# A change to a kernel

A Trainium2 kernel in raw Bass. Each change is traced through the code before it is run; then its result is given, and at the end why.

## The inputs

From the reference program:

~~~python
kernel_name = 'mk_seq_postln_d1_jaxref_r8_f9eae1'
_drawn_inputs = setup_inputs
def setup_inputs(seed: int=0):
    np.random.seed(seed)
    _w = jnp.asarray
    def _L0_attn_setup():
        import jax, jax.numpy as jnp
        import numpy as np
        import math
        B, S, HID = (2, 500, 128)
        H, W, STRIDE = (16, 64, 32)
        D = HID // H
        key = jax.random.key(seed)
        ks = jax.random.split(key, 10)
        std = 0.02
        inp = {'hidden_states': jax.random.normal(ks[0], (B, S, HID), dtype=jnp.float32), 'Wq': jax.random.normal(ks[1], (HID, HID), dtype=jnp.float32) * std, 'bq': jnp.zeros((HID,), dtype=jnp.float32), 'Wk': jax.random.normal(ks[2], (HID, HID), dtype=jnp.float32) * std, 'bk': jnp.zeros((HID,), dtype=jnp.float32), 'Wv': jax.random.normal(ks[3], (HID, HID), dtype=jnp.float32) * std, 'bv': jnp.zeros((HID,), dtype=jnp.float32), 'Wo': jax.random.normal(ks[4], (HID, HID), dtype=jnp.float32) * std, 'bo': jnp.zeros((HID,), dtype=jnp.float32), 'pos_bias': jax.random.normal(ks[5], (H, W, W), dtype=jnp.float32) * std}
        return inp
    _L0_attn_in = _L0_attn_setup()
    def _L0_ffn_setup():
        import jax, jax.numpy as jnp
        import numpy as np
        TOP_K = 2
        key = jax.random.key(seed)
        k0, k1, k2, k3, k4 = jax.random.split(key, 5)
        B, S, D, H, E = (4, 256, 128, 256, 8)
        x = jax.random.normal(k0, (B, S, D), dtype=jnp.float32)
        router_w = jax.random.normal(k1, (E, D), dtype=jnp.float32) * D ** (-0.5)
        w_gate = jax.random.normal(k2, (E, D, H), dtype=jnp.float32) * D ** (-0.5)
        w_up = jax.random.normal(k3, (E, D, H), dtype=jnp.float32) * D ** (-0.5)
        w_down = jax.random.normal(k4, (E, H, D), dtype=jnp.float32) * H ** (-0.5)
        return {'x': x, 'router_w': router_w, 'w_gate': w_gate, 'w_up': w_up, 'w_down': w_down}
    _L0_ffn_in = _L0_ffn_setup()
    _d = {'L0_attn_hidden_states': _L0_attn_in['hidden_states'], 'L0_attn_Wq': _L0_attn_in['Wq'], 'L0_attn_bq': _L0_attn_in['bq'], 'L0_attn_Wk': _L0_attn_in['Wk'], 'L0_attn_bk': _L0_attn_in['bk'], 'L0_attn_Wv': _L0_attn_in['Wv'], 'L0_attn_bv': _L0_attn_in['bv'], 'L0_attn_Wo': _L0_attn_in['Wo'], 'L0_attn_bo': _L0_attn_in['bo'], 'L0_attn_pos_bias': _L0_attn_in['pos_bias'], 'L0_ffn_router_w': _L0_ffn_in['router_w'], 'L0_ffn_w_gate': _L0_ffn_in['w_gate'], 'L0_ffn_w_up': _L0_ffn_in['w_up'], 'L0_ffn_w_down': _L0_ffn_in['w_down']}
    _x0 = _d['L0_attn_hidden_states']
    _d['L0_attn_hidden_states'] = jax.random.normal(jax.random.fold_in(jax.random.key(seed), 1), (32, 256, 128), dtype=_x0.dtype)
    del _x0
    return _d
def setup_inputs(seed=0):
    import zlib
    import numpy as np
    out = dict(_drawn_inputs(seed))
    spreads = {'L0_attn_bq': (0.0, 0.8),
     'L0_attn_bk': (0.0, 2.0),
     'L0_attn_bv': (0.0, 0.1),
     'L0_attn_bo': (0.0, 0.1)}
    factors = {'L0_attn_Wq': 7.716, 'L0_attn_Wk': 7.525, 'L0_attn_pos_bias': 26.638}
    for name, (base, spread) in spreads.items():
        noise = np.random.default_rng([zlib.crc32(name.encode()), seed]).standard_normal(out[name].shape)
        drawn = base * np.exp(spread * noise) if base else spread * noise
        out[name] = jnp.asarray(drawn.astype(out[name].dtype))
    for name, factor in factors.items():
        out[name] = (out[name] * factor).astype(out[name].dtype)
    return out
~~~

## The kernel

This version passes the check below. Parts that the changes do not touch are left out, as marked.

~~~python
from contextlib import ExitStack
import concourse.bass as bass
from concourse import mybir
F32 = mybir.dt.float32
F32R = mybir.dt.float32r
F16 = mybir.dt.float16
BF16 = mybir.dt.bfloat16
U32 = mybir.dt.uint32
I32 = mybir.dt.int32
ALU = mybir.AluOpType
ACT = mybir.ActivationFunctionType
AX_X = mybir.AxisListType.X
P = 128
B, S, DM = 32, 256, 128
H, W, STRIDE = 16, 64, 32
D = DM // H
E, HID = 8, 256
EPS = 1e-5
EULER = 2.718281828459045
SCALE = 1.0 / float(D) ** 0.5
STEPS = B // 2
TOK = 2 * S
TT = TOK // P
CHUNKS = B * S // TOK
N_TOK = B * S
TOP = 2
ROW = DM + 2
REGION = N_TOK + TOK
FULL = TOP * N_TOK // TOK
SPARE = E - 1
SLOT_CHUNKS = FULL + SPARE
AHEAD = 4
G = 4
C = 4
UNITS = [(0, 64), (128, 192), (256, 320), (384, 448), (32, 96), (288, 352), (160, 416)]
NU = len(UNITS)
SHARES = [(1.0, 0.5), (0.5, 0.5), (0.5, 1.0 / 3.0), (2.0 / 3.0, 1.0)]
TURNS = NU + 2
def share(first_token):
    w = (first_token % S) // STRIDE
    return 0 if w == 0 else 3 if w == 6 else 2 if w == 5 else 1
def place(j, g):
    return 4 * g + j
def build(nc, x, wq, bq, wk, bk, wv, bv, wo, bo, bias, bias_t, rw_t, wg, wu, wd, out):
    x1_dram = nc.dram_tensor("x1_dram", (B * S, DM), F32, kind="Internal").ap()
    scratch = nc.dram_tensor("scratch", (2, 2, 4, C, D * G, TOK), F16, kind="Internal").ap()
    slots = nc.dram_tensor("slots", (E * REGION + SPARE * TOK, ROW), F32, kind="Internal").ap()
    results = nc.dram_tensor("results", (TOP * N_TOK + (E + SPARE) * TOK, DM), F32, kind="Internal").ap()
    results_steps = results[0:TOP * N_TOK, :].rearrange("(i t p c) d -> i p t c d", t=TT, p=P, c=TOP)
    x_steps = x.rearrange("b s d -> (b s) d").rearrange("(i t p) d -> i p t d", t=TT, p=P)
    x1_steps = x1_dram.rearrange("(i t p) d -> i p t d", t=TT, p=P)
    out_steps = out.rearrange("b s d -> (b s) d").rearrange("(i t p) d -> i p t d", t=TT, p=P)
    with ExitStack() as ctx:
        def sb(name, shape, dt=F32):
            return ctx.enter_context(nc.sbuf_tensor(name, shape, dt))
        def sem(name):
            return ctx.enter_context(nc.semaphore(name))
        bank = [ctx.enter_context(nc.psum_tensor(f"bank{i}", [P, 512], F32)) for i in range(2)]
        score_ps = ctx.enter_context(nc.psum_tensor("score_ps", [P, 2, 512], F32))
        scoret_ps = ctx.enter_context(nc.psum_tensor("scoret_ps", [P, 2, 512], F32))
        o_ps = ctx.enter_context(nc.psum_tensor("o_ps", [P, 512], F32))
        ctx_ps = ctx.enter_context(nc.psum_tensor("ctx_ps", [P, 512], F32))
        ident = sb("ident", [P, P])
# ... lines 64 to 67 left out
        minus_half = sb("minus_half", [P, TT])
# ... lines 69 to 78 left out
        rows_sb = sb("rows_sb", [P, TOP, TT, ROW])
# ... lines 80 to 82 left out
        def sb(name, shape, dt=F32):
            return attention.enter_context(nc.sbuf_tensor(name, shape, dt))
# ... lines 85 to 104 left out
        x1_sb = sb("x1_sb", [P, 2, TT, P])
# ... lines 106 to 113 left out
        gate2 = sb("gate2", [P, TT, TOP])
        gsum, ginv = sb("gsum", [P, TT]), sb("ginv", [P, TT])
# ... lines 116 to 120 left out
        x1t_ps, x1t_ready, rows_made = sem("x1t_ps"), sem("x1t_ready"), sem("rows_made")
# ... lines 122 to 145 left out
        recip_done, norm_done = sem("recip_done"), sem("norm_done")
        ctx_done, ctxt_ready, wo_ps = sem("ctx_done"), sem("ctxt_ready"), sem("wo_ps")
        res_done, stats_done, mv_done = sem("res_done"), sem("stats_done"), sem("mv_done")
        ve_done, rstd_done, x1_done, x1_out = sem("ve_done"), sem("rstd_done"), sem("x1_done"), sem("x1_out")
        w_in, rw_in = sem("w_in"), sem("rw_in")
        w_high, w_low = sem("w_high"), sem("w_low")
        load_in, xt2_ps = [sem("load_in0"), sem("load_in1")], sem("xt2_ps")
        x_high, x_low, meta_taken = sem("x_high"), sem("x_low"), sem("meta_taken")
        tables, table_at, filled, made_tables = sem("tables"), sem("table_at"), sem("filled"), sem("made_tables")
        fill_made, tables_begun = sem("fill_made"), sem("tables_begun")
        gate_ps, up_ps, silu_done, h_done = sem("gate_ps"), sem("up_ps"), sem("silu_done"), sem("h_done")
        y_ps, scaled, result_out = sem("y_ps"), sem("scaled"), [sem("result_out0"), sem("result_out1")]
        final_in = [sem(f"final_in{n}") for n in range(AHEAD)]
        sum_done, acc_done = sem("sum_done"), sem("acc_done")
        stats2_done, mv2_done, ve2_done, rstd2_done, y_done, y_out = (
            sem(n) for n in ("stats2_done", "mv2_done", "ve2_done", "rstd2_done", "y_done", "y_out"))
        N_CONST = 8
        LINKS = 15
        def after(eng, semaphore, count):
            if not isinstance(count, int) or count > 0:
                eng.wait_ge(semaphore, count)
        def settle(eng):
            eng.nop(nofuse=True)
        def there(k):
            return not isinstance(k, int) or k < STEPS
        def all_steps(eng, step):
            for i in range(STEPS):
                step(i, i % 2, i == 0, i == STEPS - 1)
        def scatter(k):
            nc.gpsimd.wait_ge(chain, LINKS * (k + 1))
            settle(nc.gpsimd)
            nc.gpsimd.wait_ge(rows_made, k + 1)
            settle(nc.gpsimd)
            for c in range(TOP):
                for q in range(TT):
                    n = TT * c + q
                    nc.gpsimd.indirect_dma_start(slots, bass.IndirectOffsetOnAxis(ap=slot_at[:, n:n + 1], axis=0),
                                                 rows_sb[:, c, q, :], None).then_inc(scattered, 16)
        with nc.Block() as block:
            @block.sync
            def _(sp):
# ... lines 187 to 191 left out
                def load(k, par):
                    after(sp, xt_ps, k)
                    settle(sp)
                    after(sp, xb_ready, k - 1)
                    settle(sp)
                    sp.dma_start(x_sb[:, par, :, :], x_steps[k]).then_inc(x_in, 16)
# ... lines 198 to 226 left out
                def stacks_s(k, par):
                    after(sp, s_ready, NU * (k - 1))
                    settle(sp)
                    stacks(k, par, 0, s_stacked)
                def stacks_t(k, par):
                    after(sp, st_ready, NU * (k - 1))
                    settle(sp)
                    stacks(k, par, 1, t_stacked)
                def weights():
                    sp.dma_start(wgu_sb[:, :, 0:HID], wg.rearrange("e d h -> d e h")).then_inc(w_in, 16)
                    sp.dma_start(wgu_sb[:, :, HID:2 * HID], wu.rearrange("e d h -> d e h")).then_inc(w_in, 16)
                    sp.dma_start(wd_sb[:, :, :, :], wd.rearrange("e (n p) d -> p e n d", p=P)).then_inc(w_in, 16)
# ... lines 239 to 242 left out
                    settle(sp)
                    for a in range(2):
                        sp.dma_start(max_rows[a:a + 1, :, :], maxt_sb[:, 64 * a:64 * a + 64]).then_inc(rows_in, 16)
                def store(k, par):
                    sp.wait_ge(x1_done, k + 1)
                    settle(sp)
                    sp.dma_start(x1_steps[k], x1_sb[:, par, :, :]).then_inc(x1_out, 16)
                def step(i, par, first, last):
                    if there(i + 1):
                        stacks_t(i + 1, 1 - par)
                    if there(i + 3):
                        load(i + 3, 1 - par)
                    if not first:
                        store(i - 1, 1 - par)
                    if there(i + 2):
                        halves_out(i + 2, par)
                        stacks_s(i + 2, par)
                    if there(i + 1):
                        rows(i + 1)
# ... lines 262 to 272 left out
                for n in range(SPARE):
                    at = E * REGION + n * TOK
                    sp.dma_start(slots[at:at + TOK, :].rearrange("(t p) c -> p t c", p=P), fill[:, n, :, :]).then_inc(filled, 16)
                all_steps(sp, step)
                store(STEPS - 1, 1)
                sp.wait_ge(x1_out, 16 * STEPS)
            @block.gpsimd
            def _(pool):
                count = [0]
                def link(ins):
                    count[0] += 1
                    ins.then_inc(made, 1)
                    pool.wait_ge(made, count[0])
# ... lines 286 to 305 left out
                def split(k):
                    after(pool, scratched, 16 * 2 * C * k)
                    for n in range(2):
# ... lines 309 to 311 left out
                        pool.wait_ge(halves, 4 * k + 2 * n + 1)
                        pool.tensor_tensor(qk_hl[:, n, 1, :], qk_f[:, n, :], qk_hl[:, n, 0, :], ALU.subtract).then_inc(halves, 1)
                def norm(k, par):
                    pool.wait_ge(mv_done, k + 1)
                    settle(pool)
                    pool.tensor_scalar(ve[:, :], mean_var[:, :, 1], EPS, None, ALU.add).then_inc(ve_done, 1)
                    pool.wait_ge(ve_done, k + 1)
                    pool.tensor_tensor(rstd[:, :], ve[:, :], minus_half[:, :], ALU.pow).then_inc(rstd_done, 1)
                    pool.wait_ge(rstd_done, k + 1)
                    after(pool, x1_out, 16 * k)
                    settle(pool)
                    for t in range(TT):
                        last = pool.tensor_scalar(x1_sb[:, par, t, :], res[:, t, :], mean_var[:, t, 0:1], rstd[:, t:t + 1],
                                                  ALU.subtract, ALU.mult)
                    last.then_inc(x1_done, 1)
                def powers(k):
                    pool.wait_ge(neg_done, k + 1)
                    settle(pool)
                    pool.tensor_tensor(expo[:, :], euler[:, :], neg_top[:, :], ALU.pow).then_inc(expo_done, 1)
                def step(i, par, first, last):
                    if not first:
                        norm(i - 1, 1 - par)
                    if there(i + 1):
                        add_bias(i + 1, 1 - par)
                    if there(i + 2):
                        split(i + 2)
                    if not first:
                        powers(i - 1)
                        scatter(i - 1)
# ... lines 341 to 440 left out
            def _(dve):
# ... lines 442 to 481 left out
                def link(ins, k, n):
                    ins.then_inc(chain, 1)
                    dve.wait_ge(chain, LINKS * k + n)
                    settle(dve)
# ... lines 486 to 503 left out
                def gates(k):
# ... lines 505 to 510 left out
                    link(dve.reciprocal(ginv[:, :], gsum[:, :]), k, 10)
                    after(dve, scattered, 16 * TOP * TT * k)
                    settle(dve)
                    last = dve.tensor_tensor(rows_sb[:, :, :, DM], gate2[:, :, :].rearrange("p t c -> p c t"),
                                             ginv[:, :].unsqueeze(1).to_broadcast([P, TOP, TT]), ALU.mult)
                    if not (isinstance(k, int) and k == 0):
                        last = dve.tensor_scalar(rows_sb[:, :, :, DM + 1], rows_sb[:, :, :, DM + 1], float(TOP * TOK), None,
                                                 ALU.add)
# ... lines 519 to 760 left out
        def sb(name, shape, dt=F32):
            return ctx.enter_context(nc.sbuf_tensor(name, shape, dt))
# ... lines 763 to 776 left out
        expert_f, first_f, used, unused, spare_at, at_f = (sb(n, [P, SLOT_CHUNKS]) for n in
                                                            ("expert_f", "first_f", "used", "unused", "spare_at", "at_f"))
        expert_at, first_at = sb("expert_at", [P, SLOT_CHUNKS], I32), sb("first_at", [P, SLOT_CHUNKS], I32)
        xin = sb("xin", [P, 2, TT, ROW])
        x_hi, x_lo = sb("x_hi", [P, 2, TOK], F32R), sb("x_lo", [P, 2, TOK], F32R)
        meta = sb("meta", [P, 2, TT, 2])
        silu_sb = sb("silu_sb", [P, 2, TOK])
        h_sb = sb("h_sb", [P, 2, 2, TOK])
        scaled_sb = sb("scaled_sb", [P, 2, TT, DM])
        result_at = [sb(f"result_at{n}", [P, TT], U32) for n in range(2)]
        with nc.Block() as block:
            def table_value(eng, table, s, largest):
                at = table[0:1, s:s + 1] if isinstance(s, int) else table[0:1, bass.ds(s, 1)]
                return eng.value_load(at, min_val=0, max_val=largest)
            def all_chunks(eng, chunk):
                chunk(0, 0, 0)
                chunk(1, 1, 0)
                pairs = (SLOT_CHUNKS - 3) // 2
                with eng.Fori(1, pairs) as t:
                    chunk(2 * t, 0, t)
                    chunk(2 * t + 1, 1, t)
                for s in range(2 * pairs, SLOT_CHUNKS):
                    chunk(s, s % 2, s // 2)
            @block.sync
            def _(sp):
                sp.wait_ge(fill_made, 3)
                for e in range(0, E, 2):
                    at = sp.value_load(fill_at[0:1, e:e + 1], min_val=REGION * e, max_val=REGION * e + N_TOK)
                    sp.dma_start(slots[bass.ds(at, TOK), :].rearrange("(t p) c -> p t c", p=P),
                                 fill[:, e, :, :]).then_inc(filled, 16)
                sp.wait_ge(filled, 16 * (SPARE + E))
                sp.wait_ge(scattered, 16 * TOP * TT * STEPS)
                sp.wait_ge(tables, 1)
                def load(s, par):
                    after(sp, xt2_ps, s - 1)
                    settle(sp)
                    after(sp, meta_taken, s - 1)
                    settle(sp)
                    at = table_value(sp, first_at, s, E * REGION + (SPARE - 1) * TOK)
                    sp.dma_start(xin[:, par, :, :],
                                 slots[bass.ds(at, TOK), :].rearrange("(t p) c -> p t c", p=P)).then_inc(load_in[par], 16)
                def chunk(s, par, pair):
                    load(s, par)
                all_chunks(sp, chunk)
            @block.gpsimd
            def _(pool):
                pool.iota(region[:, :], pattern=[[REGION, E]], base=0, channel_multiplier=0,
                          allow_small_or_imprecise_dtypes=True).then_inc(table_at, 1)
                pool.iota(marks[:, :, :], pattern=[[0, E], [TOK, CHUNKS]], base=0, channel_multiplier=0,
                          allow_small_or_imprecise_dtypes=True).then_inc(table_at, 1)
                pool.iota(upto[:, :, :], pattern=[[1, E], [-1, E]], base=0, channel_multiplier=0,
                          allow_small_or_imprecise_dtypes=True).then_inc(table_at, 1)
                pool.iota(number[:, :, :], pattern=[[1, SLOT_CHUNKS], [0, E]], base=0, channel_multiplier=0,
                          allow_small_or_imprecise_dtypes=True).then_inc(table_at, 1)
                scatter(STEPS - 1)
                def chunk(s, par, pair):
                    pool.wait_ge(scaled, s + 1)
                    settle(pool)
                    for t in range(TT):
                        pool.indirect_dma_start(results, bass.IndirectOffsetOnAxis(ap=result_at[par][:, t:t + 1], axis=0),
                                                scaled_sb[:, par, t, :], None).then_inc(result_out[par], 16)
                all_chunks(pool, chunk)
                for par in range(2):
                    pool.wait_ge(result_out[par], 16 * TT * ((SLOT_CHUNKS + 1 - par) // 2))
            @block.scalar
            def _(act):
                def high(s, par):
                    act.wait_ge(xt2_ps, s + 1)
                    after(act, up_ps, 2 * (s - 1))
                    settle(act)
                    act.copy(x_hi[:, par, :], bank[par][:, :]).then_inc(x_high, 1)
                def weights_high(s, par):
                    e = table_value(act, expert_at, s, E - 1)
                    after(act, up_ps, 2 * (s - 1))
                    settle(act)
                    act.copy(wgu_hi[:, par, :], wgu_sb[:, e, :]).then_inc(w_high, 1)
                def silu(s, hh):
                    act.wait_ge(gate_ps, 2 * s + hh + 1)
                    after(act, h_done, 2 * s + hh - 1)
                    act.activation(silu_sb[:, hh, :], (score_ps, scoret_ps)[hh][:, 0, :], ACT.Silu).then_inc(silu_done, 1)
                def chunk(s, par, pair):
                    silu(s, 0)
                    if not (isinstance(s, int) and s == SLOT_CHUNKS - 1):
                        weights_high(s + 1, 1 - par)
                        high(s + 1, 1 - par)
                    silu(s, 1)
                for e in range(1, E, 2):
                    at = act.value_load(fill_at[0:1, e:e + 1], min_val=REGION * e, max_val=REGION * e + N_TOK)
                    act.dma_start(slots[bass.ds(at, TOK), :].rearrange("(t p) c -> p t c", p=P),
                                  fill[:, e, :, :]).then_inc(filled, 16)
                act.wait_ge(w_in, 48)
                act.wait_ge(tables, 1)
                weights_high(0, 0)
                high(0, 0)
                all_chunks(act, chunk)
            @block.vector
            def _(dve):
                done = [0]
                def link(ins):
                    done[0] += 1
                    ins.then_inc(made_tables, 1)
                    dve.wait_ge(made_tables, done[0])
# ... lines 879 to 908 left out
                def weights_low(s, par):
                    e = table_value(dve, expert_at, s, E - 1)
                    dve.wait_ge(w_high, s + 1)
                    after(dve, up_ps, 2 * (s - 1))
                    settle(dve)
                    dve.tensor_tensor(wgu_lo[:, par, :], wgu_sb[:, e, :], wgu_hi[:, par, :].bitcast(F32),
                                      ALU.subtract).then_inc(w_low, 1)
                def low(s, par):
                    dve.wait_ge(x_high, s + 1)
                    after(dve, up_ps, 2 * (s - 1))
                    settle(dve)
                    dve.tensor_tensor(x_lo[:, par, :], bank[par][:, :], x_hi[:, par, :].bitcast(F32),
                                      ALU.subtract).then_inc(x_low, 1)
                def hidden(s, b, hh):
                    dve.wait_ge(silu_done, 2 * s + hh + 1)
                    dve.wait_ge(up_ps, 2 * s + hh + 1)
                    after(dve, y_ps, s - 1)
                    dve.tensor_tensor(h_sb[:, b, hh, :], silu_sb[:, hh, :], (score_ps, scoret_ps)[hh][:, 1, :],
                                      ALU.mult).then_inc(h_done, 1)
                def scale(s, par, pair):
                    dve.wait_ge(y_ps, s + 1)
                    after(dve, result_out[par], 16 * TT * pair)
                    settle(dve)
                    y = (o_ps, ctx_ps)[par]
                    dve.wait_ge(meta_taken, s + 1)
                    settle(dve)
                    dve.tensor_copy(result_at[par][:, :], meta[:, par, :, 1])
                    for t in range(TT):
                        last = dve.tensor_scalar(scaled_sb[:, par, t, :], y[:, t * P:(t + 1) * P],
                                                 meta[:, par, t, 0:1], None, ALU.mult)
                    last.then_inc(scaled, 1)
                def chunk(s, par, pair):
                    after(dve, scaled, s - 1)
                    settle(dve)
                    dve.tensor_copy(meta[:, par, :, :], xin[:, par, :, DM:ROW]).then_inc(meta_taken, 1)
                    hidden(s, par, 0)
                    if not (isinstance(s, int) and s == SLOT_CHUNKS - 1):
                        weights_low(s + 1, 1 - par)
                        low(s + 1, 1 - par)
                    hidden(s, par, 1)
                    if not (isinstance(s, int) and s == 0):
                        scale(s - 1, 1 - par, pair - 1 + par)
                weights_low(0, 0)
                low(0, 0)
                all_chunks(dve, chunk)
                scale(SLOT_CHUNKS - 1, (SLOT_CHUNKS - 1) % 2, (SLOT_CHUNKS - 1) // 2)
            @block.tensor
            def _(pe):
                pe.wait_ge(w_in, 48)
                pe.wait_ge(tables, 1)
                def turn(s, par, t):
                    pe.wait_ge(load_in[par], 16 * (t + 1))
                    after(pe, x_low, s - 1)
                    for q in range(TT):
                        last = pe.transpose(bank[par][:, q * P:(q + 1) * P], xin[:, par, q, 0:DM], ident[:, :])
                    last.then_inc(xt2_ps, 1)
                def gate_up(s, par, hh):
                    after(pe, h_done, 2 * s + hh - 1)
                    if hh == 0:
                        pe.wait_ge(x_low, s + 1)
                        pe.wait_ge(w_low, s + 1)
                    for n, signal in ((0, gate_ps), (1, up_ps)):
                        cols = slice(n * HID + hh * P, n * HID + hh * P + P)
                        out_ps = (score_ps, scoret_ps)[hh][:, n, :]
                        pe.matmul(out_ps, wgu_hi[:, par, cols], x_lo[:, par, :], start=True, stop=False)
                        pe.matmul(out_ps, wgu_lo[:, par, cols], x_hi[:, par, :], start=False, stop=False)
                        pe.matmul(out_ps, wgu_hi[:, par, cols], x_hi[:, par, :], start=False, stop=True).then_inc(signal, 1)
                def down(s, par):
                    e = table_value(pe, expert_at, s, E - 1)
                    pe.wait_ge(h_done, 2 * s + 2)
                    after(pe, scaled, s - 1)
                    y = (o_ps, ctx_ps)[par]
                    for t in range(TT):
                        cols = slice(t * P, (t + 1) * P)
                        for c in range(2):
                            last = pe.matmul(y[:, cols], h_sb[:, par, c, cols], wd_sb[:, e, c, :],
                                             start=(c == 0), stop=(c == 1))
                    last.then_inc(y_ps, 1)
                def chunk(s, par, pair):
                    gate_up(s, par, 0)
                    if not (isinstance(s, int) and s == SLOT_CHUNKS - 1):
                        turn(s + 1, 1 - par, pair + par)
                    gate_up(s, par, 1)
                    if not (isinstance(s, int) and s == 0):
                        down(s - 1, 1 - par)
                turn(0, 0, 0)
                all_chunks(pe, chunk)
                down(SLOT_CHUNKS - 1, (SLOT_CHUNKS - 1) % 2)
        final_x = sb("final_x", [P, AHEAD, TT, DM])
        final_y = sb("final_y", [P, AHEAD, TT, TOP, DM])
        total_sb = sb("total_sb", [P, AHEAD, TT, DM])
        stats2, mv2 = sb("stats2", [P, TT, 6]), sb("mv2", [P, 2, TT, 2])
        ve2, rstd2 = sb("ve2", [P, TT]), sb("rstd2", [P, 2, TT])
        y_sb = sb("y_sb", [P, 2, TT, DM])
        with nc.Block() as block:
            @block.sync
            def _(sp):
                def load(k, par):
                    after(sp, acc_done, k + 1 - AHEAD)
                    sp.dma_start(final_x[:, par, :, :], x1_steps[k]).then_inc(final_in[par], 16)
                    sp.dma_start(final_y[:, par, :, :, :], results_steps[k]).then_inc(final_in[par], 16)
                for k in range(CHUNKS):
                    load(k, k % AHEAD)
            @block.gpsimd
            def _(pool):
                def choices(k, buf):
                    pool.wait_ge(final_in[buf], 32 * (k // AHEAD + 1))
                    after(pool, y_done, k + 1 - AHEAD)
                    pool.tensor_tensor(total_sb[:, buf, :, :], final_y[:, buf, :, 0, :], final_y[:, buf, :, 1, :],
                                       ALU.add).then_inc(sum_done, 1)
                choices(0, 0)
                for k in range(CHUNKS):
                    if k + 1 < CHUNKS:
                        choices(k + 1, (k + 1) % AHEAD)
                    after(pool, rstd2_done, k)
                    pool.wait_ge(mv2_done, k + 1)
                    pool.tensor_scalar(ve2[:, :], mv2[:, k % 2, :, 1], EPS, None, ALU.add).then_inc(ve2_done, 1)
                    pool.wait_ge(ve2_done, k + 1)
                    after(pool, y_done, k - 1)
                    pool.tensor_tensor(rstd2[:, k % 2, :], ve2[:, :], minus_half[:, :], ALU.pow).then_inc(rstd2_done, 1)
            @block.scalar
            def _(act):
                for k in range(CHUNKS):
                    act.wait_ge(y_done, k + 1)
                    after(act, y_out, 16 * k)
                    act.dma_start(out_steps[k], y_sb[:, k % 2, :, :]).then_inc(y_out, 16)
                act.wait_ge(y_out, 16 * CHUNKS)
            @block.vector
            def _(dve):
                def normalise_out(k, par):
                    buf = k % AHEAD
                    dve.wait_ge(rstd2_done, k + 1)
                    after(dve, y_out, 16 * (k - 1))
                    for t in range(TT):
                        last = dve.tensor_scalar(y_sb[:, par, t, :], total_sb[:, buf, t, :], mv2[:, par, t, 0:1],
                                                 rstd2[:, par, t:t + 1], ALU.subtract, ALU.mult)
                    last.then_inc(y_done, 1)
                for k in range(CHUNKS):
                    par, buf = k % 2, k % AHEAD
                    dve.wait_ge(sum_done, k + 1)
                    dve.tensor_tensor(total_sb[:, buf, :, :], total_sb[:, buf, :, :], final_x[:, buf, :, :],
                                      ALU.add).then_inc(acc_done, 1)
                    dve.wait_ge(acc_done, k + 1)
                    for t in range(TT):
                        last = dve.bn_stats(stats2[:, t, :], total_sb[:, buf, t, :])
                    last.then_inc(stats2_done, 1)
                    dve.wait_ge(stats2_done, k + 1)
                    after(dve, y_done, k - 1)
                    for t in range(TT):
                        last = dve.bn_aggr(mv2[:, par, t, :], stats2[:, t, :])
                    last.then_inc(mv2_done, 1)
                    if k:
                        normalise_out(k - 1, 1 - par)
                normalise_out(CHUNKS - 1, (CHUNKS - 1) % 2)
def kernel(**inputs):
    import numpy as np
    import concourse.bacc as bacc
# ... lines 1066 to 1075 left out
    bias = a["pos_bias"][order]
# ... lines 1077 to 1084 left out
    for name, v in arrays.items():
        v = np.ascontiguousarray(v)
        feeds[f"in_{name}"] = v
        args.append(nc.dram_tensor(f"in_{name}", v.shape, mb.dt.from_np(v.dtype), kind="ExternalInput").ap())
    args.append(nc.dram_tensor("out_0", (B, S, DM), mb.dt.float32, kind="ExternalOutput").ap())
# ... lines 1090 to 1093 left out
~~~

## The check

Each version is built for the chip and then run in the instruction-level simulator with its race detector on. The run must end, and the outputs must be finite and agree with the reference within bounds. A version can fail by a data race, a semaphore race, a deadlock, NaN or inf, wrong values, a read of memory that it has not written, or a refusal by the build. The simulator fills memory that was never written with NaN and refuses most reads of bytes that still belong to an earlier tile. The race detector takes semaphore waits and drains, with what follows from them, as order. Queue order serves between TensorE's matmuls and transposes, except in the row-tile case below; on another engine it does not order a compute instruction's write after an earlier compute instruction's read, whatever the distance. It also counts as data races, when nothing orders them, two engines on one PSUM bank and 32-partition quadrant, reads included; two matmuls from different row tiles of one tiling mode into one bank and quadrant; and two Pool instructions in which different Q7 cores both read or both write the same 16 partitions, the cores being counted from each operand's start partition. A wait on an engine's compute instruction covers its earlier compute instructions. Most reads of SBUF or PSUM bytes last written under another tensor's name are refused, padding included.

## Change 1, to the kernel above

~~~diff
--- before.py
+++ after.py
@@ -29,7 +29,8 @@
 FULL = TOP * N_TOK // TOK
 SPARE = E - 1
 SLOT_CHUNKS = FULL + SPARE
-AHEAD = 4
+AHEAD = 8
+XBUF = 4
 G = 4
 C = 4
 UNITS = [(0, 64), (128, 192), (256, 320), (384, 448), (32, 96), (288, 352), (160, 416)]
@@ -42,14 +43,12 @@
 def place(j, g):
     return 4 * g + j
 def build(nc, x, wq, bq, wk, bk, wv, bv, wo, bo, bias, bias_t, rw_t, wg, wu, wd, out):
-    x1_dram = nc.dram_tensor("x1_dram", (B * S, DM), F32, kind="Internal").ap()
     scratch = nc.dram_tensor("scratch", (2, 2, 4, C, D * G, TOK), F16, kind="Internal").ap()
     slots = nc.dram_tensor("slots", (E * REGION + SPARE * TOK, ROW), F32, kind="Internal").ap()
     results = nc.dram_tensor("results", (TOP * N_TOK + (E + SPARE) * TOK, DM), F32, kind="Internal").ap()
-    results_steps = results[0:TOP * N_TOK, :].rearrange("(i t p c) d -> i p t c d", t=TT, p=P, c=TOP)
+    results_steps = results[0:TOP * N_TOK, :].rearrange("(i p t c) d -> i p (t c d)", t=TT, p=P, c=TOP)
     x_steps = x.rearrange("b s d -> (b s) d").rearrange("(i t p) d -> i p t d", t=TT, p=P)
-    x1_steps = x1_dram.rearrange("(i t p) d -> i p t d", t=TT, p=P)
-    out_steps = out.rearrange("b s d -> (b s) d").rearrange("(i t p) d -> i p t d", t=TT, p=P)
+    out_steps = out.rearrange("b s d -> (b s) d").rearrange("(i p t) d -> i p (t d)", t=TT, p=P)
     with ExitStack() as ctx:
         def sb(name, shape, dt=F32):
             return ctx.enter_context(nc.sbuf_tensor(name, shape, dt))
@@ -146,19 +145,20 @@
         recip_done, norm_done = sem("recip_done"), sem("norm_done")
         ctx_done, ctxt_ready, wo_ps = sem("ctx_done"), sem("ctxt_ready"), sem("wo_ps")
         res_done, stats_done, mv_done = sem("res_done"), sem("stats_done"), sem("mv_done")
-        ve_done, rstd_done, x1_done, x1_out = sem("ve_done"), sem("rstd_done"), sem("x1_done"), sem("x1_out")
+        ve_done, rstd_done, x1_done = sem("ve_done"), sem("rstd_done"), sem("x1_done")
         w_in, rw_in = sem("w_in"), sem("rw_in")
         w_high, w_low = sem("w_high"), sem("w_low")
-        load_in, xt2_ps = [sem("load_in0"), sem("load_in1")], sem("xt2_ps")
+        load_in, xt2_ps = [sem(f"load_in{n}") for n in range(XBUF)], sem("xt2_ps")
         x_high, x_low, meta_taken = sem("x_high"), sem("x_low"), sem("meta_taken")
         tables, table_at, filled, made_tables = sem("tables"), sem("table_at"), sem("filled"), sem("made_tables")
         fill_made, tables_begun = sem("fill_made"), sem("tables_begun")
         gate_ps, up_ps, silu_done, h_done = sem("gate_ps"), sem("up_ps"), sem("silu_done"), sem("h_done")
         y_ps, scaled, result_out = sem("y_ps"), sem("scaled"), [sem("result_out0"), sem("result_out1")]
         final_in = [sem(f"final_in{n}") for n in range(AHEAD)]
-        sum_done, acc_done = sem("sum_done"), sem("acc_done")
-        stats2_done, mv2_done, ve2_done, rstd2_done, y_done, y_out = (
-            sem(n) for n in ("stats2_done", "mv2_done", "ve2_done", "rstd2_done", "y_done", "y_out"))
+        sum_done, shift2_done = sem("sum_done"), sem("shift2_done")
+        stats2_done, mv2_done, ve2_done, rstd2_done, y_done = (
+            sem(n) for n in ("stats2_done", "mv2_done", "ve2_done", "rstd2_done", "y_done"))
+        y_out = [sem(f"y_out{n}") for n in range(4)]
         N_CONST = 8
         LINKS = 15
         def after(eng, semaphore, count):
@@ -243,17 +243,11 @@
                     settle(sp)
                     for a in range(2):
                         sp.dma_start(max_rows[a:a + 1, :, :], maxt_sb[:, 64 * a:64 * a + 64]).then_inc(rows_in, 16)
-                def store(k, par):
-                    sp.wait_ge(x1_done, k + 1)
-                    settle(sp)
-                    sp.dma_start(x1_steps[k], x1_sb[:, par, :, :]).then_inc(x1_out, 16)
                 def step(i, par, first, last):
                     if there(i + 1):
                         stacks_t(i + 1, 1 - par)
                     if there(i + 3):
                         load(i + 3, 1 - par)
-                    if not first:
-                        store(i - 1, 1 - par)
                     if there(i + 2):
                         halves_out(i + 2, par)
                         stacks_s(i + 2, par)
@@ -274,8 +268,6 @@
                     at = E * REGION + n * TOK
                     sp.dma_start(slots[at:at + TOK, :].rearrange("(t p) c -> p t c", p=P), fill[:, n, :, :]).then_inc(filled, 16)
                 all_steps(sp, step)
-                store(STEPS - 1, 1)
-                sp.wait_ge(x1_out, 16 * STEPS)
             @block.gpsimd
             def _(pool):
                 count = [0]
@@ -318,7 +310,7 @@
                     pool.wait_ge(ve_done, k + 1)
                     pool.tensor_tensor(rstd[:, :], ve[:, :], minus_half[:, :], ALU.pow).then_inc(rstd_done, 1)
                     pool.wait_ge(rstd_done, k + 1)
-                    after(pool, x1_out, 16 * k)
+                    after(pool, rows_made, k - 1)
                     settle(pool)
                     for t in range(TT):
                         last = pool.tensor_scalar(x1_sb[:, par, t, :], res[:, t, :], mean_var[:, t, 0:1], rstd[:, t:t + 1],
@@ -511,8 +503,10 @@
                     link(dve.reciprocal(ginv[:, :], gsum[:, :]), k, 10)
                     after(dve, scattered, 16 * TOP * TT * k)
                     settle(dve)
-                    last = dve.tensor_tensor(rows_sb[:, :, :, DM], gate2[:, :, :].rearrange("p t c -> p c t"),
-                                             ginv[:, :].unsqueeze(1).to_broadcast([P, TOP, TT]), ALU.mult)
+                    last = dve.scalar_tensor_tensor(out=rows_sb[:, :, :, DM], in0=gate2[:, :, :].rearrange("p t c -> p c t"),
+                                                    scalar=float(TOP),
+                                                    in1=ginv[:, :].unsqueeze(1).to_broadcast([P, TOP, TT]),
+                                                    op0=ALU.mult, op1=ALU.mult)
                     if not (isinstance(k, int) and k == 0):
                         last = dve.tensor_scalar(rows_sb[:, :, :, DM + 1], rows_sb[:, :, :, DM + 1], float(TOP * TOK), None,
                                                  ALU.add)
@@ -777,26 +771,27 @@
         expert_f, first_f, used, unused, spare_at, at_f = (sb(n, [P, SLOT_CHUNKS]) for n in
                                                             ("expert_f", "first_f", "used", "unused", "spare_at", "at_f"))
         expert_at, first_at = sb("expert_at", [P, SLOT_CHUNKS], I32), sb("first_at", [P, SLOT_CHUNKS], I32)
-        xin = sb("xin", [P, 2, TT, ROW])
+        xin = sb("xin", [P, XBUF, TT, ROW])
         x_hi, x_lo = sb("x_hi", [P, 2, TOK], F32R), sb("x_lo", [P, 2, TOK], F32R)
         meta = sb("meta", [P, 2, TT, 2])
         silu_sb = sb("silu_sb", [P, 2, TOK])
         h_sb = sb("h_sb", [P, 2, 2, TOK])
         scaled_sb = sb("scaled_sb", [P, 2, TT, DM])
         result_at = [sb(f"result_at{n}", [P, TT], U32) for n in range(2)]
+        final_y = sb("final_y", [P, AHEAD, TT, TOP, DM])
         with nc.Block() as block:
             def table_value(eng, table, s, largest):
                 at = table[0:1, s:s + 1] if isinstance(s, int) else table[0:1, bass.ds(s, 1)]
                 return eng.value_load(at, min_val=0, max_val=largest)
             def all_chunks(eng, chunk):
-                chunk(0, 0, 0)
-                chunk(1, 1, 0)
-                pairs = (SLOT_CHUNKS - 3) // 2
-                with eng.Fori(1, pairs) as t:
-                    chunk(2 * t, 0, t)
-                    chunk(2 * t + 1, 1, t)
-                for s in range(2 * pairs, SLOT_CHUNKS):
-                    chunk(s, s % 2, s // 2)
+                for s in range(XBUF):
+                    chunk(s, s % 2, s // 2, s, 0)
+                quads = SLOT_CHUNKS // XBUF
+                with eng.Fori(1, quads) as t:
+                    for j in range(XBUF):
+                        chunk(XBUF * t + j, j % 2, 2 * t + j // 2, j, t)
+                for s in range(XBUF * quads, SLOT_CHUNKS):
+                    chunk(s, s % 2, s // 2, s % XBUF, s // XBUF)
             @block.sync
             def _(sp):
                 sp.wait_ge(fill_made, 3)
@@ -807,17 +802,21 @@
                 sp.wait_ge(filled, 16 * (SPARE + E))
                 sp.wait_ge(scattered, 16 * TOP * TT * STEPS)
                 sp.wait_ge(tables, 1)
-                def load(s, par):
-                    after(sp, xt2_ps, s - 1)
-                    settle(sp)
-                    after(sp, meta_taken, s - 1)
+                def load(s, buf):
+                    after(sp, scaled, s + 1 - XBUF)
                     settle(sp)
                     at = table_value(sp, first_at, s, E * REGION + (SPARE - 1) * TOK)
-                    sp.dma_start(xin[:, par, :, :],
-                                 slots[bass.ds(at, TOK), :].rearrange("(t p) c -> p t c", p=P)).then_inc(load_in[par], 16)
-                def chunk(s, par, pair):
-                    load(s, par)
+                    sp.dma_start(xin[:, buf, :, :],
+                                 slots[bass.ds(at, TOK), :].rearrange("(t p) c -> p t c", p=P)).then_inc(load_in[buf], 16)
+                def chunk(s, par, pair, buf, quad):
+                    load(s, buf)
                 all_chunks(sp, chunk)
+                for par in range(2):
+                    sp.wait_ge(result_out[par], 16 * TT * ((SLOT_CHUNKS + 1 - par) // 2))
+                    settle(sp)
+                for k in range(AHEAD):
+                    sp.dma_start(final_y[:, k, :, :, :].rearrange("p t c d -> p (t c d)"),
+                                 results_steps[k]).then_inc(final_in[k], 16)
             @block.gpsimd
             def _(pool):
                 pool.iota(region[:, :], pattern=[[REGION, E]], base=0, channel_multiplier=0,
@@ -829,15 +828,13 @@
                 pool.iota(number[:, :, :], pattern=[[1, SLOT_CHUNKS], [0, E]], base=0, channel_multiplier=0,
                           allow_small_or_imprecise_dtypes=True).then_inc(table_at, 1)
                 scatter(STEPS - 1)
-                def chunk(s, par, pair):
+                def chunk(s, par, pair, buf, quad):
                     pool.wait_ge(scaled, s + 1)
                     settle(pool)
                     for t in range(TT):
                         pool.indirect_dma_start(results, bass.IndirectOffsetOnAxis(ap=result_at[par][:, t:t + 1], axis=0),
                                                 scaled_sb[:, par, t, :], None).then_inc(result_out[par], 16)
                 all_chunks(pool, chunk)
-                for par in range(2):
-                    pool.wait_ge(result_out[par], 16 * TT * ((SLOT_CHUNKS + 1 - par) // 2))
             @block.scalar
             def _(act):
                 def high(s, par):
@@ -854,7 +851,7 @@
                     act.wait_ge(gate_ps, 2 * s + hh + 1)
                     after(act, h_done, 2 * s + hh - 1)
                     act.activation(silu_sb[:, hh, :], (score_ps, scoret_ps)[hh][:, 0, :], ACT.Silu).then_inc(silu_done, 1)
-                def chunk(s, par, pair):
+                def chunk(s, par, pair, buf, quad):
                     silu(s, 0)
                     if not (isinstance(s, int) and s == SLOT_CHUNKS - 1):
                         weights_high(s + 1, 1 - par)
@@ -925,7 +922,7 @@
                     after(dve, y_ps, s - 1)
                     dve.tensor_tensor(h_sb[:, b, hh, :], silu_sb[:, hh, :], (score_ps, scoret_ps)[hh][:, 1, :],
                                       ALU.mult).then_inc(h_done, 1)
-                def scale(s, par, pair):
+                def scale(s, par, pair, buf):
                     dve.wait_ge(y_ps, s + 1)
                     after(dve, result_out[par], 16 * TT * pair)
                     settle(dve)
@@ -934,33 +931,34 @@
                     settle(dve)
                     dve.tensor_copy(result_at[par][:, :], meta[:, par, :, 1])
                     for t in range(TT):
-                        last = dve.tensor_scalar(scaled_sb[:, par, t, :], y[:, t * P:(t + 1) * P],
-                                                 meta[:, par, t, 0:1], None, ALU.mult)
+                        last = dve.scalar_tensor_tensor(out=scaled_sb[:, par, t, :], in0=y[:, t * P:(t + 1) * P],
+                                                        scalar=meta[:, par, t, 0:1], in1=xin[:, buf, t, 0:DM],
+                                                        op0=ALU.mult, op1=ALU.add)
                     last.then_inc(scaled, 1)
-                def chunk(s, par, pair):
+                def chunk(s, par, pair, buf, quad):
                     after(dve, scaled, s - 1)
                     settle(dve)
-                    dve.tensor_copy(meta[:, par, :, :], xin[:, par, :, DM:ROW]).then_inc(meta_taken, 1)
+                    dve.tensor_copy(meta[:, par, :, :], xin[:, buf, :, DM:ROW]).then_inc(meta_taken, 1)
                     hidden(s, par, 0)
                     if not (isinstance(s, int) and s == SLOT_CHUNKS - 1):
                         weights_low(s + 1, 1 - par)
                         low(s + 1, 1 - par)
                     hidden(s, par, 1)
                     if not (isinstance(s, int) and s == 0):
-                        scale(s - 1, 1 - par, pair - 1 + par)
+                        scale(s - 1, 1 - par, pair - 1 + par, (buf - 1) % XBUF)
                 weights_low(0, 0)
                 low(0, 0)
                 all_chunks(dve, chunk)
-                scale(SLOT_CHUNKS - 1, (SLOT_CHUNKS - 1) % 2, (SLOT_CHUNKS - 1) // 2)
+                scale(SLOT_CHUNKS - 1, (SLOT_CHUNKS - 1) % 2, (SLOT_CHUNKS - 1) // 2, (SLOT_CHUNKS - 1) % XBUF)
             @block.tensor
             def _(pe):
                 pe.wait_ge(w_in, 48)
                 pe.wait_ge(tables, 1)
-                def turn(s, par, t):
-                    pe.wait_ge(load_in[par], 16 * (t + 1))
+                def turn(s, par, buf, t):
+                    pe.wait_ge(load_in[buf], 16 * (t + 1))
                     after(pe, x_low, s - 1)
                     for q in range(TT):
-                        last = pe.transpose(bank[par][:, q * P:(q + 1) * P], xin[:, par, q, 0:DM], ident[:, :])
+                        last = pe.transpose(bank[par][:, q * P:(q + 1) * P], xin[:, buf, q, 0:DM], ident[:, :])
                     last.then_inc(xt2_ps, 1)
                 def gate_up(s, par, hh):
                     after(pe, h_done, 2 * s + hh - 1)
@@ -984,82 +982,79 @@
                             last = pe.matmul(y[:, cols], h_sb[:, par, c, cols], wd_sb[:, e, c, :],
                                              start=(c == 0), stop=(c == 1))
                     last.then_inc(y_ps, 1)
-                def chunk(s, par, pair):
+                def chunk(s, par, pair, buf, quad):
                     gate_up(s, par, 0)
                     if not (isinstance(s, int) and s == SLOT_CHUNKS - 1):
-                        turn(s + 1, 1 - par, pair + par)
+                        turn(s + 1, 1 - par, (buf + 1) % XBUF, quad + (buf + 1) // XBUF)
                     gate_up(s, par, 1)
                     if not (isinstance(s, int) and s == 0):
                         down(s - 1, 1 - par)
-                turn(0, 0, 0)
+                turn(0, 0, 0, 0)
                 all_chunks(pe, chunk)
                 down(SLOT_CHUNKS - 1, (SLOT_CHUNKS - 1) % 2)
-        final_x = sb("final_x", [P, AHEAD, TT, DM])
-        final_y = sb("final_y", [P, AHEAD, TT, TOP, DM])
-        total_sb = sb("total_sb", [P, AHEAD, TT, DM])
-        stats2, mv2 = sb("stats2", [P, TT, 6]), sb("mv2", [P, 2, TT, 2])
-        ve2, rstd2 = sb("ve2", [P, TT]), sb("rstd2", [P, 2, TT])
-        y_sb = sb("y_sb", [P, 2, TT, DM])
+        total_sb = sb("total_sb", [P, 4, TT, DM])
+        stats2, mv2 = sb("stats2", [P, 2, TT, 6]), sb("mv2", [P, 4, TT, 2])
+        ve2, rstd2, shift2 = sb("ve2", [P, TT]), sb("rstd2", [P, 4, TT]), sb("shift2", [P, 4, TT])
+        y_sb = sb("y_sb", [P, 4, TT, DM])
         with nc.Block() as block:
             @block.sync
             def _(sp):
-                def load(k, par):
-                    after(sp, acc_done, k + 1 - AHEAD)
-                    sp.dma_start(final_x[:, par, :, :], x1_steps[k]).then_inc(final_in[par], 16)
-                    sp.dma_start(final_y[:, par, :, :, :], results_steps[k]).then_inc(final_in[par], 16)
                 for k in range(CHUNKS):
-                    load(k, k % AHEAD)
+                    if k + AHEAD < CHUNKS:
+                        sp.wait_ge(sum_done, k + 1)
+                        sp.dma_start(final_y[:, k, :, :, :].rearrange("p t c d -> p (t c d)"),
+                                     results_steps[k + AHEAD]).then_inc(final_in[k], 16)
+                    sp.wait_ge(y_done, k + 1)
+                    sp.dma_start(out_steps[k], y_sb[:, k % 4, :, :].rearrange("p t d -> p (t d)")).then_inc(y_out[k % 4], 16)
+                for n in range(4):
+                    sp.wait_ge(y_out[n], 16 * CHUNKS // 4)
             @block.gpsimd
             def _(pool):
-                def choices(k, buf):
-                    pool.wait_ge(final_in[buf], 32 * (k // AHEAD + 1))
-                    after(pool, y_done, k + 1 - AHEAD)
-                    pool.tensor_tensor(total_sb[:, buf, :, :], final_y[:, buf, :, 0, :], final_y[:, buf, :, 1, :],
-                                       ALU.add).then_inc(sum_done, 1)
-                choices(0, 0)
                 for k in range(CHUNKS):
-                    if k + 1 < CHUNKS:
-                        choices(k + 1, (k + 1) % AHEAD)
+                    pool.wait_ge(mv2_done, k + 1)
                     after(pool, rstd2_done, k)
-                    pool.wait_ge(mv2_done, k + 1)
-                    pool.tensor_scalar(ve2[:, :], mv2[:, k % 2, :, 1], EPS, None, ALU.add).then_inc(ve2_done, 1)
+                    pool.tensor_scalar(ve2[:, :], mv2[:, k % 4, :, 1], float(TOP * TOP) * EPS, None, ALU.add).then_inc(ve2_done, 1)
                     pool.wait_ge(ve2_done, k + 1)
-                    after(pool, y_done, k - 1)
-                    pool.tensor_tensor(rstd2[:, k % 2, :], ve2[:, :], minus_half[:, :], ALU.pow).then_inc(rstd2_done, 1)
+                    after(pool, y_done, k - 3)
+                    pool.tensor_tensor(rstd2[:, k % 4, :], ve2[:, :], minus_half[:, :], ALU.pow).then_inc(rstd2_done, 1)
             @block.scalar
             def _(act):
                 for k in range(CHUNKS):
-                    act.wait_ge(y_done, k + 1)
-                    after(act, y_out, 16 * k)
-                    act.dma_start(out_steps[k], y_sb[:, k % 2, :, :]).then_inc(y_out, 16)
-                act.wait_ge(y_out, 16 * CHUNKS)
+                    act.wait_ge(shift2_done, k + 1)
+                    after(act, y_out[k % 4], 16 * (k // 4))
+                    for t in range(TT):
+                        last = act.activation(y_sb[:, k % 4, t, :], total_sb[:, k % 4, t, :], ACT.Identity,
+                                              bias=shift2[:, k % 4, t:t + 1], scale=rstd2[:, k % 4, t:t + 1])
+                    last.then_inc(y_done, 1)
             @block.vector
             def _(dve):
-                def normalise_out(k, par):
-                    buf = k % AHEAD
+                def choices(k):
+                    dve.wait_ge(final_in[k % AHEAD], 16 * (k // AHEAD + 1))
+                    after(dve, y_done, k - 3)
+                    dve.tensor_tensor(total_sb[:, k % 4, :, :], final_y[:, k % AHEAD, :, 0, :], final_y[:, k % AHEAD, :, 1, :],
+                                      ALU.add).then_inc(sum_done, 1)
+                def shift(k):
                     dve.wait_ge(rstd2_done, k + 1)
-                    after(dve, y_out, 16 * (k - 1))
-                    for t in range(TT):
-                        last = dve.tensor_scalar(y_sb[:, par, t, :], total_sb[:, buf, t, :], mv2[:, par, t, 0:1],
-                                                 rstd2[:, par, t:t + 1], ALU.subtract, ALU.mult)
-                    last.then_inc(y_done, 1)
+                    after(dve, y_done, k - 3)
+                    dve.scalar_tensor_tensor(out=shift2[:, k % 4, :], in0=mv2[:, k % 4, :, 0], scalar=-1.0,
+                                             in1=rstd2[:, k % 4, :], op0=ALU.mult, op1=ALU.mult).then_inc(shift2_done, 1)
+                choices(0)
                 for k in range(CHUNKS):
-                    par, buf = k % 2, k % AHEAD
                     dve.wait_ge(sum_done, k + 1)
-                    dve.tensor_tensor(total_sb[:, buf, :, :], total_sb[:, buf, :, :], final_x[:, buf, :, :],
-                                      ALU.add).then_inc(acc_done, 1)
-                    dve.wait_ge(acc_done, k + 1)
-                    for t in range(TT):
-                        last = dve.bn_stats(stats2[:, t, :], total_sb[:, buf, t, :])
+                    after(dve, mv2_done, k - 1)
+                    for t in range(TT):
+                        last = dve.bn_stats(stats2[:, k % 2, t, :], total_sb[:, k % 4, t, :])
                     last.then_inc(stats2_done, 1)
+                    if k + 1 < CHUNKS:
+                        choices(k + 1)
                     dve.wait_ge(stats2_done, k + 1)
-                    after(dve, y_done, k - 1)
-                    for t in range(TT):
-                        last = dve.bn_aggr(mv2[:, par, t, :], stats2[:, t, :])
+                    after(dve, shift2_done, k - 3)
+                    for t in range(TT):
+                        last = dve.bn_aggr(mv2[:, k % 4, t, :], stats2[:, k % 2, t, :])
                     last.then_inc(mv2_done, 1)
                     if k:
-                        normalise_out(k - 1, 1 - par)
-                normalise_out(CHUNKS - 1, (CHUNKS - 1) % 2)
+                        shift(k - 1)
+                shift(CHUNKS - 1)
 def kernel(**inputs):
     import numpy as np
     import concourse.bacc as bacc
~~~

### Trace

1. The diff, in order.
   - Constants: `AHEAD = 8`, `XBUF = 4`.
   - DRAM: `x1_dram` goes; `results_steps` and `out_steps` become "(i p t ...)" views with a merged free dimension.
   - Semaphores: `x1_out` and `acc_done` go; `load_in` has 4; `shift2_done` is new; `y_out` is a list of 4.
   - Block 1: SP `store` and its final wait go; `norm` waits on `rows_made`; `gates` writes 2·gate.
   - Block 2: `xin` has 4 buffers, `final_y` moves forward, `all_chunks` is unrolled by 4, `load` waits on `scaled`, `scale` adds `xin`, and SP waits on `result_out` and prefetches `final_y`.
   - Block 3: rewritten. DVE sums, ACT normalises, SP loads and stores.

2. Arithmetic. Does dropping x1 from the last block lose the residual? Each choice now stores 2·g·y + x1, since the gate column is (gate2·2.0)·ginv and `scale` adds `xin[:, buf, t, 0:DM]`. Two choices sum to 2(Σg·y + x1). Mean doubles and variance is fourfold; `float(TOP * TOP) * EPS` is 4·EPS, so rstd is exactly halved and the output is the same. The filler of `rows_sb[..., 0:DM]` is not printed, but those columns are already the expert input that `turn` transposes, in F32. The row match holds: `y[:, t*P:(t+1)*P]` on partition p is slot row t·128+p, as is `xin[p, buf, t]`.

3. Layout. Result row 2·token+c is unchanged. The new view gives partition p of chunk i tokens 512i+4p+t, and `out_steps` uses the same formula. Strides are t 256, c 128, d 1, so "(t c d)" merges into 1024 contiguous elements; for out, "(t d)" is 512. Work in block 3 is per token, so the permutation cancels.

4. Removed `store`. Its waits were `x1_done >= k+1` on SP, and `x1_out` in `norm`. Is x1_sb[par] still protected? `norm(k)` runs in Pool step k+1. In Pool step k, `scatter(k-1)` already waited for `chain >= 15*k` and `rows_made >= k`. The chain passes through gates(k-1), which need the logits of k-1 and so its transposes. That is later than k-2, the last user of that buffer, so the new wait `rows_made >= k-1` is already met and cannot block. On SP, the lost wait said only that step i-1 had been normalised; `stacks_s`, `stacks_t` and `load` print their own waits, while those of `halves_out` and `rows` are left out. Both handle data of step i or later, about which x1_done = i says little. No reliance shows in the printed lines. The final `x1_out` wait guarded only the store itself.

5. `all_chunks`. SLOT_CHUNKS = 32+7 = 39 and quads = 9. The old form, `Fori(1, 18)` followed by s = 36, shows the end is exclusive. New: 0..3, then t = 1..8 giving 4..35, then 36, 37, 38 with buf 0, 1, 2 and quad 9. `pair` = 2t+j//2 = s//2 in all places. `scale(s-1, ..., pair-1+par, (buf-1)%4)`: s = 4 gives pair 1, buf 3; s = 5 gives pair 2, buf 0. Both are right.

6. `xin` reuse. `load(s)` waits `scaled >= s-3`, so scale(s-4) has ended; s = 3 gives 0 and no wait, s = 4 gives 1, s = 38 gives 35. Is the PE transpose of s-4 covered? scale(s-4) waited for `y_ps >= s-3`, raised by `down(s-4)`, later on PE than `turn(s-4)`; a wait on a compute instruction covers earlier compute instructions of that engine. The meta copy is earlier on DVE. Covered.

7. `load_in` counts. turn(s+1) uses buf (buf+1)%4 and quad+(buf+1)//4: s = 3 gives buf 0, count 32; s = 35 gives buf 0, quad 9, count 160, its tenth load. Load s+4 follows a wait that follows load s, so two increments never overlap. DVE reads `xin` with no direct wait, but low(s) waits `x_high`, which follows `xt2_ps`, which follows `load_in`. Can load stall the ring? Load(s) needs scale(s-4), in DVE chunk s-3, which needs only loads up to s-2. No cycle.

8. New operand in `scale`: in0 in PSUM, scalar and in1 in SBUF. That is one PSUM tensor input, within the PSUM rule of the Trainium skill, and all start at partition 0. The scalar `meta` was awaited by `meta_taken >= s+1`. The `gates` operand has an immediate scalar and SBUF inputs at partition 0.

9. Prefetch on SP: the waits are 16·4·20 = 1280 and 16·4·19 = 1216, every increment of each parity. Pool's scatters need nothing from SP beyond the loads already issued. `final_y[:, k]` for k = 0..7 then loads after all result writes landed. No other tensor shares its bytes in blocks 2 and 3.

10. Block 3 loads. `choices(k)` waits `final_in[k%8] >= 16*(k//8+1)`: 16 for k = 0..7, 32 for 8..15. SP reloads slot k after `sum_done >= k+1`, which follows the read. For choices(8), in DVE trip 7, SP trip 0 has long issued the load.

11. Block 3 buffers, four deep.
   - `choices(k+1)` waits `y_done >= k-2`: ACT finished chunk k-3, the previous user of `total_sb[(k+1)%4]`; its bn_stats lies behind that through mv2 and rstd2.
   - `stats2[k%2]`: `mv2_done >= k-1` covers aggr(k-2).
   - `mv2[k%4]`: `shift2_done >= k-3` covers shift(k-4), which waited for Pool's read through `rstd2_done`.
   - `rstd2[k%4]`: `y_done >= k-3` covers ACT(k-4), which waited for shift(k-4).
   - `shift2`: shift(k) waits the same. `ve2`: `rstd2_done >= k` covers the pow.
   - `y_sb`: `y_out[k%4] >= 16*(k//4)`; k = 4 waits 16, k = 15 waits 48. The final wait is 64 = four stores each.

12. Deadlock in block 3? DVE trip k needs ACT k-3, whose shift ran in trip k-2. Shift(k-1) needs Pool k-1, which needs y_done k-4. ACT k needs store k-4, which SP issues after y_done k-3. Everything points backwards. For k = 15 the closing `shift(15)` needs only mv2 of 15 and earlier outputs.

13. ACT: Identity of rstd·x + shift with shift = -mean·rstd, matching scale·in+bias. The Trainium skill states that scale and bias may be per-partition pointer operands and that identity is a cheap function. Rounding is small for normalised rows.

14. Space: `final_y` is 32 KiB, `xin` gains 4160 bytes, `total_sb` and `y_sb` are 8 KiB each. The phase's printed large tensors are far below 208 KiB; the total cannot be formed. More unrolled `value_load` calls use more registers, whose handling is not printed.

15. Weighing: no printed line yields a fault. The riskiest new access is DVE's late read of `xin` against the reload, closed by `after(sp, scaled, s + 1 - XBUF)`. What remains is unseen waits of block 1 and builder limits. The forecast is a pass.

Verdict before the run: it passes the check (chance of passing: 85 in 100).

### Result

The version passed the check. It also gave the right result on a Trainium2 chip.

## Why change 1 passed

A near version failed with a semaphore race:

~~~text
SemaphoreRace: Activation (I-15774) waits for semaphore $190 y_out >= 16, which can be met by SP (I-15611) (incremented it to 16) and also by SP (I-15623) (incremented it to 64): on hardware the wait may pass after either.
~~~

From that version to this one:

~~~diff
--- before.py
+++ after.py
@@ -157,6 +157,7 @@
         final_in = [sem(f"final_in{n}") for n in range(AHEAD)]
         sum_done, shift2_done = sem("sum_done"), sem("shift2_done")
-        stats2_done, mv2_done, ve2_done, rstd2_done, y_done, y_out = (
-            sem(n) for n in ("stats2_done", "mv2_done", "ve2_done", "rstd2_done", "y_done", "y_out"))
+        stats2_done, mv2_done, ve2_done, rstd2_done, y_done = (
+            sem(n) for n in ("stats2_done", "mv2_done", "ve2_done", "rstd2_done", "y_done"))
+        y_out = [sem(f"y_out{n}") for n in range(4)]
         N_CONST = 8
         LINKS = 15
@@ -1005,6 +1006,7 @@
                                      results_steps[k + AHEAD]).then_inc(final_in[k], 16)
                     sp.wait_ge(y_done, k + 1)
-                    sp.dma_start(out_steps[k], y_sb[:, k % 4, :, :].rearrange("p t d -> p (t d)")).then_inc(y_out, 16)
-                sp.wait_ge(y_out, 16 * CHUNKS)
+                    sp.dma_start(out_steps[k], y_sb[:, k % 4, :, :].rearrange("p t d -> p (t d)")).then_inc(y_out[k % 4], 16)
+                for n in range(4):
+                    sp.wait_ge(y_out[n], 16 * CHUNKS // 4)
             @block.gpsimd
             def _(pool):
@@ -1020,5 +1022,5 @@
                 for k in range(CHUNKS):
                     act.wait_ge(shift2_done, k + 1)
-                    after(act, y_out, 16 * (k - 3))
+                    after(act, y_out[k % 4], 16 * (k // 4))
                     for t in range(TT):
                         last = act.activation(y_sb[:, k % 4, t, :], total_sb[:, k % 4, t, :], ACT.Identity,
~~~

The weak place is the store ring of the last block. SP issues store k after `sp.wait_ge(y_done, k + 1)` without awaiting earlier stores, so several can be in flight.

The near version counted them on one semaphore and had ACT wait on `after(act, y_out, 16 * (k - 3))`. At k = 4 that is 16, which a store other than store 0 can supply. The message says so: `y_out >= 16` can be met by SP (I-15611), which incremented it to 16, or by SP (I-15623), which incremented it to 64, the fourth increment. Those are likely the stores of chunks 0 and 3. ACT could then overwrite `y_sb[:, 0]` while store 0 still read it.

Here store k increments `y_out[k % 4]`, and ACT waits for `16 * (k // 4)` on that one. Store k+4 needs `y_done >= k+5`, hence ACT k+4, which has awaited store k in full. Each semaphore thus has one store in flight, and k = 4 waits for 16 from store 0 alone. The last waits are 64 = four stores each.

The ground is in the Trainium skill's DMA page: SDMA engines finish independently, so where a wait counts only some of the in-flight DMAs on one semaphore, the others can fill its count; the page's cure is one semaphore per slot. What the near version does on a chip is not run; by that page it could corrupt output.

The trace in hindsight. The forecast was right. Recounted: 39 chunks, waits of 1280 and 1216, load count 160, `y_out` waits of 16, 48 and 64, `final_y` 32 KiB.

Step 11 decided the ring that the near version broke, but gave only the counts; it did not say why no other store can meet the wait. Step 7 made that argument for `load_in` only. Step 15 named the `xin` reload as riskiest.

Steps 2 and 4 rested on left-out lines (the filler of `rows_sb`, `halves_out`, `rows`) and step 14 on an unseen total and register handling; the result settles these for this version.

To carry over. When a change deepens a store ring, check, for each wait on a partial count, that every DMA increment it does not count is ordered after the wait or after the increments it counts; if one is not, giving each slot its own semaphore restores that order.
